# A change to a kernel

A Trainium2 kernel in raw Bass. Each change is traced through the code before it is run; then its result is given, and at the end why.

## The inputs

The reference program's inputs, by name, type and shape:

~~~text
L0_attn_x: float32 [2, 1024, 256]
L0_attn_Wqkv: float32 [256, 768]
L0_attn_Wproj: float32 [256, 256]
L0_attn_lambda_q1: float32 [8]
L0_attn_lambda_k1: float32 [8]
L0_attn_lambda_q2: float32 [8]
L0_attn_lambda_k2: float32 [8]
L0_ffn_w_router: float32 [256]
L0_ffn_wq: float32 [256, 2048]
L0_ffn_bq: float32 [2048]
L0_ffn_wk: float32 [256, 1024]
L0_ffn_bk: float32 [1024]
L0_ffn_wv: float32 [256, 1024]
L0_ffn_bv: float32 [1024]
L0_ffn_wo: float32 [2048, 256]
L0_ffn_w_gate: float32 [256, 1024]
L0_ffn_w_up: float32 [256, 1024]
L0_ffn_w_down: float32 [1024, 256]
L0_ffn_ln1_w: float32 [256]
L0_ffn_ln2_w: float32 [256]
L1_attn_memory: float32 [256, 128]
L1_attn_Wq: float32 [1024, 256]
L1_attn_Wk: float32 [1024, 128]
L1_attn_Wv: float32 [1024, 128]
L1_attn_Wo: float32 [256, 1024]
L1_attn_log_beta: float32 [8]
L1_attn_g_state: float32 [256]
L1_attn_b_state: float32 [256]
L1_attn_g_mem: float32 [128]
L1_attn_b_mem: float32 [128]
L1_ffn_W_fc: float32 [1024, 256]
L1_ffn_W_proj: float32 [256, 1024]
~~~

## The kernel

This version passes the check below. Parts that the changes do not touch are left out, as marked.

~~~python
from contextlib import ExitStack
import numpy as np
import concourse.bass as bass
from concourse import mybir
F32 = mybir.dt.float32
BF16 = mybir.dt.bfloat16
ALU = mybir.AluOpType
ACT = mybir.ActivationFunctionType
AX = mybir.AxisListType
ds = bass.ds
P = 128
B, T, D = 2, 1024, 256
NT = B * T // P
TB = T // P
KC = D // P
GT = 4
NG = NT // GT
LN_EPS = 1e-5
# ... lines 19 to 42 left out
def hold(eng, sem, value, passed):
    eng.wait_ge(sem, value)
    if not isinstance(value, int):
        eng.sem_inc(passed, 1)
class Semaphores:
    def __init__(self, nc, ctx, prefix=""):
        self.nc, self.ctx, self.prefix, self.made = nc, ctx, prefix, []
    def __call__(self, name):
        self.made.append(self.ctx.enter_context(self.nc.semaphore(self.prefix + name)))
        return self.made[-1]
    def clear(self):
        with self.nc.Block() as block:
            @block.gpsimd
            def _(pool):
                for s in self.made:
                    pool.sem_clear(s)
class Count:
    def __init__(self, eng, sem):
        self.eng, self.sem, self.n, self.base = eng, sem, 0, 0
    def step(self, ins):
        ins.then_inc(self.sem, 1)
        self.n += 1
        return ins
    def join(self):
        self.eng.wait_ge(self.sem, self.base + self.n)
    def link(self, ins):
        self.step(ins)
        self.join()
def attention_inputs(nc, K, w_qkv_in, x_in, lam_in):
    X, ident, qk_parts, VA = K.X, K.ident, K.qk_parts, K.VA
    with ExitStack() as ctx:
        sb = lambda n, s, d=F32: ctx.enter_context(nc.sbuf_tensor(n, s, d))
        sem = Semaphores(nc, ctx)
        w = sb("a0_w", [P, KC, 3 * D])
        xn = sb("a0_xn", [P, GT, D])
        xT = sb("a0_xT", [P, KC, GT * P])
        stats = sb("a0_stats", [P, NT, 6])
        mv = sb("a0_mv", [P, NT, 2])
        rstd = sb("a0_rstd", [P, NT])
        mhalf = K.mhalf
# ... lines 83 to 86 left out
        turned = ctx.enter_context(nc.psum_tensor("a0_turned", [P, KC, GT * P], F32))
# ... lines 88 to 90 left out
        s_ident, s_rstd, s_pool, s_dve, s_act = (sem("a0_s_ident"), sem("a0_s_rstd"), sem("a0_s_pool"),
                                                 sem("a0_s_dve"), sem("a0_s_act"))
        s_stat = sem("a0_s_stat")
        s_xn, s_turned, s_xT, s_qk, s_v = sem("a0_s_xn"), sem("a0_s_turned"), sem("a0_s_xT"), sem("a0_s_qk"), sem("a0_s_v")
# ... lines 95 to 97 left out
        block = ctx.enter_context(nc.Block())
# ... lines 99 to 106 left out
            def in_order(g):
                hold(sp, s_lo, 4 * g + 4, K.s_held)
                sp.dma_start(qk_parts.rearrange("j s c t -> c (j s) t")[:, :, ds(g * GT * P, GT * P)],
                             parts[:].rearrange("p j s t -> p (j s) t")).then_inc(s_parts, 16)
                hold(sp, s_parts, 16 * g + 16, K.s_held)
# ... lines 112 to 136 left out
            def in_order(g):
                for j in range(4):
                    hold(pool, s_rest, 4 * g + j + 1, K.s_held)
                    pool.tensor_copy(parts[:, j, 1, :], rest[:, j, :]).then_inc(s_mid, 1)
# ... lines 141 to 147 left out
        def _(dve):
# ... lines 149 to 167 left out
            def normal(g):
                dve.wait_ge(s_turned, g)
                for k in range(GT):
                    dve.tensor_scalar(xn[:, k, :], X[:, ds(g * GT + k, 1), :], mv[:, ds(g * GT + k, 1), 0],
                                      rstd[:, ds(g * GT + k, 1)], ALU.subtract, ALU.mult).then_inc(s_xn, 1)
# ... lines 173 to 191 left out
        def _(act):
            act.wait_ge(s_lame, 1)
            act.activation(lam_s[:, 2:4], lam_s[:, 0:2], ACT.Exp).then_inc(s_lame, 1)
            def in_order(g):
                act.wait_ge(s_turned, g + 1)
                act.wait_ge(s_v, g)
                act.activation(xT[:], turned[:], ACT.Copy).then_inc(s_xT, 1)
                act.wait_ge(s_parts, 16 * g)
                for j in range(4):
                    act.wait_ge(s_qk, 4 * g + j + 1)
                    act.activation(parts[:, j, 0, :], qk_ps[:, j, :], ACT.Copy).then_inc(s_hi, 1)
            in_order(0)
            with act.Fori(1, NG) as g:
                in_order(g)
# ... lines 206 to 232 left out
def attention_heads(nc, K):
# ... lines 234 to 238 left out
    with ExitStack() as ctx:
        sb = lambda n, s, d=F32: ctx.enter_context(nc.sbuf_tensor("a1_" + n, s, d))
        ps = lambda n, s, d=F32: ctx.enter_context(nc.psum_tensor("a1_" + n, s, d))
        sem = Semaphores(nc, ctx, "a1_")
# ... lines 243 to 253 left out
        sq, ms, r = sb("sq", [P, NT, VD0]), sb("ms", [P, NT]), K.rms
        nat, sc, OT, misc = ps("nat", [P, 2, 512]), ps("sc", [P, 3, 512]), ps("OT", [P, T]), ps("misc", [P, 512])
        W, G = K.W_raw, 2 * NWG // H0
# ... lines 257 to 266 left out
        block = ctx.enter_context(nc.Block())
# ... lines 268 to 314 left out
        def _(pool):
# ... lines 316 to 319 left out
            def outputs(h):
# ... lines 321 to 334 left out
            def ternary(h):
# ... lines 336 to 339 left out
                link = lambda ins: (e.step(ins), hold(pool, s_tern, e.base + e.n, K.s_held))
# ... lines 341 to 357 left out
            def period(h):
                if h.next(1).exists():
                    values_of(h.next(1))
                for n in DIAG_CHUNKS:
# ... lines 362 to 364 left out
                    col, last = 0, None
                    for kt, q0, w in PROB_CHUNKS[n]:
                        if q0 == kt * P:
                            v = PT[:, n % 3, :, col:col + P]
                            last = pool.affine_select(out=v, in_=v, compare_op=ALU.is_ge, fill=0.0, base=0,
# ... lines 370 to 386 left out
        def _(dve):
            dve.memset(mpart[:], NEG).then_inc(s_mdve, 1)
            dve.wait_ge(s_mdve, 1)
            def unit_maxima(h, u):
# ... lines 391 to 395 left out
                src = nat[:, u % 2, 0:cnt * w].rearrange("p (a w) -> p a w", a=cnt)
# ... lines 397 to 401 left out
            def split(h):
# ... lines 403 to 416 left out
            def outputs(h):
                dve.wait_ge(s_ons, h.count(2, 2))
                dve.wait_ge(s_tn, h.count(1, 1))
                dve.reciprocal(rec[:], ONS[:, :, :, VD0]).then_inc(s_rec, 1)
                dve.wait_ge(s_rec, h.count(2, 1))
                dve.tensor_scalar(rec[:, :, 2:4], rec[:, :, 2:4], K.neglam[:, 0:1], None, ALU.mult).then_inc(s_rec, 1)
            def squares(h):
                dve.wait_ge(s_sq, h.count(1, 1))
                dve.tensor_reduce(ms[:], sq[:], AX.X, ALU.add).then_inc(s_sum, 1)
                dve.wait_ge(s_sum, h.count(1, 1))
                c = (1.0 - LAMBDA_INIT) ** -2
                dve.tensor_scalar(r[:, :, ds(h.n, 1)].rearrange("p t a -> p (t a)"), ms[:], c / VD0, c * LN_EPS, ALU.mult,
                                  ALU.add).then_inc(s_ms, 1)
            def period(h):
                first, second = h.next(1), h.next(2)
# ... lines 432 to 458 left out
        def _(act):
# ... lines 460 to 467 left out
            def period(h):
                last = h.next(-1)
# ... lines 470 to 489 left out
        def _(pe):
# ... lines 491 to 510 left out
            def maxima(h):
                first, second = h.next(1), h.next(2)
# ... lines 513 to 564 left out
            def period(h):
                last, between = h.next(-1), maxima(h)
# ... lines 567 to 587 left out
            last = Head(0, H0 - 1)
# ... lines 589 to 592 left out
def add_normalised(nc, ctx, K, name, semaphore):
    sb = lambda n, s, d=F32: ctx.enter_context(nc.sbuf_tensor(f"{name}_{n}", s, d))
    sem = lambda n: semaphore(f"{name}_{n}")
    stats, mv, rstd, ys = sb("stats", [P, GT, 6]), sb("mv", [P, GT, 2]), sb("rstd", [P, GT]), sb("ys", [P, GT, D])
    s_stat, s_mv, s_var, s_rstd, s_ys, s_add = (sem("s_stat"), sem("s_mv"), sem("s_var"), sem("s_rstd"), sem("s_ys"),
                                                sem("s_add"))
    class Tail:
        added = s_add
        scaled = s_ys
        def vector(self, dve, y_ps, g, between=None):
            for k in range(GT):
                dve.bn_stats(stats[:, k, :], y_ps[:, k, :]).then_inc(s_stat, 1)
            hold(dve, s_stat, GT * g + GT, K.s_held)
            for k in range(GT):
                dve.bn_aggr(mv[:, k, :], stats[:, k, :]).then_inc(s_mv, 1)
# ... lines 608 to 610 left out
            dve.wait_ge(s_add, g)
            for k in range(GT):
                dve.tensor_scalar(ys[:, k, :], y_ps[:, k, :], mv[:, k, 0:1], rstd[:, k:k + 1], ALU.subtract,
                                  ALU.mult).then_inc(s_ys, 1)
        def gpsimd(self, pool, g):
            hold(pool, s_mv, GT * g + GT, K.s_held)
            hold(pool, s_ys, GT * g, K.s_held)
            pool.tensor_scalar(rstd[:], mv[:, :, 1], LN_EPS, None, ALU.add).then_inc(s_var, 1)
            pool.wait_ge(s_var, g + 1)
            pool.tensor_tensor(rstd[:], rstd[:], K.mhalf[:, 0:GT], ALU.pow).then_inc(s_rstd, 1)
            pool.wait_ge(s_ys, GT * g + GT)
            x = K.X[:, ds(g * GT, GT), :]
            pool.tensor_tensor(x, x, ys[:], ALU.add).then_inc(s_add, 1)
    return Tail()
def attention_output(nc, K):
    DIFF = K.DIFF
    with ExitStack() as ctx:
        sb = lambda n, s, d=F32: ctx.enter_context(nc.sbuf_tensor(n, s, d))
        sem = Semaphores(nc, ctx)
        r = K.rms
        dn = sb("a2_dn", [P, GT, D])
        dT = sb("a2_dT", [P, KC, GT * P])
# ... lines 633 to 644 stand in the diff
            def scaled(g):
                dve.wait_ge(s_turned, g)
                for k in range(GT):
                    dve.tensor_tensor(dn[:, k, :].rearrange("p (h d) -> p h d", h=H0),
                                      DIFF[:, ds(g * GT + k, 1), :, :].rearrange("p t h d -> p (t h) d"),
                                      r[:, ds(g * GT + k, 1), :].rearrange("p t (h a) -> p (t h) a", a=1)
                                      .broadcast_to([P, H0, VD0]), ALU.mult).then_inc(s_dn, 1)
            def in_order(g, last=False):
                if not last:
                    scaled(g + 1)
                dve.wait_ge(s_y, g + 1)
                tail.vector(dve, y_ps, g)
            scaled(0)
            in_order(0)
            with dve.Fori(1, NG - 1) as g:
                in_order(g)
            in_order(NG - 1, last=True)
        @block.gpsimd
        def _(pool):
            def in_order(g):
                tail.gpsimd(pool, g)
            in_order(0)
            with pool.Fori(1, NG) as g:
# ... lines 668 to 680 stand in the diff
                pe.wait_ge(s_dn, GT * g + GT)
                pe.wait_ge(s_dT, g)
                for k in range(GT):
                    for m in range(KC):
                        ins = pe.transpose(turned[:, m, k * P:(k + 1) * P], dn[:, k, m * P:(m + 1) * P], K.ident[:])
                ins.then_inc(s_turned, 1)
            def in_order(g, last=False):
                pe.wait_ge(s_dT, g + 1)
                pe.wait_ge(tail.scaled, GT * g)
                for k in range(GT):
                    for m in range(KC):
                        ins = pe.matmul(y_ps[:, k, :], dT[:, m, k * P:(k + 1) * P], K.w_proj[:, m, :],
                                        start=(m == 0), stop=(m == KC - 1))
# ... lines 694 to 704 stand in the diff
    K.lam_in, K.neglam = sb("lam_in", [P, 4, HD0]), sb("neglam", [P, 1])
    K.QS, K.KS = sb("QS", [P, 3, 2, B * T], BF16), sb("KS", [P, 3, 2, B * T], BF16)
    K.rms = sb("rms", [P, NT, H0])
    K.W_raw = sb("W_raw", [P, 2 * NWG, WG])
    K.s_ffn = ctx.enter_context(nc.semaphore("s_ffn"))
    K.qk_parts = nc.dram_tensor("qk_parts", [4, 3, P, B * T], BF16, kind="Internal").ap()
TOPK = T // 8
S = B * TOPK
# ... lines 713 to 721 left out
def route(nc, K, w):
    HS, ET, SEL = K.HS, K.ET, K.SEL
    with ExitStack() as ctx:
        sb = lambda n, s, d=F32: ctx.enter_context(nc.sbuf_tensor(n, s, d))
        ps = lambda n, s, d=F32: ctx.enter_context(nc.psum_tensor(n, s, d))
        sem = Semaphores(nc, ctx)
        stats, mv, rstd = sb("b0_stats", [P, NT, 6]), sb("b0_mv", [P, NT, 2]), sb("b0_rstd", [P, NT])
# ... lines 729 to 735 left out
        before = sb("b0_before", [P, P])
# ... lines 737 to 744 left out
        (s_st, s_mv, s_rstd, s_hs, s_sc, s_spr, s_srow, s_hit, s_tot, s_sel, s_rank, s_rc, s_e, s_et, s_etc, s_g, s_gc, s_pool,
         s_cst) = (
            sem("b0_" + n) for n in "st mv rstd hs sc spr srow hit tot sel rank rc e et etc g gc pool cst".split())
        brow, s_brow, s_bt = sb("b0_brow", [H1 + KV1, 2, HD1]), sem("b0_brow_s"), sem("b0_bt")
        ctx.callback(sem.clear)
        block = ctx.enter_context(nc.Block())
        @block.sync
        def _(sp):
            load_routed(sp, K, w, ROUTED_LOADS[:1])
            hh = HD1 // 2
            for r0, n, src in ((0, H1, w["bq"]), (H1, KV1, w["bk"])):
                rows = src.rearrange("(h d) -> h d", d=HD1)
                sp.dma_start(brow[r0:r0 + n, 0, :], rows).then_inc(s_brow, 16)
                sp.dma_start(brow[r0:r0 + n, 1, 0:hh], rows[:, hh:HD1]).then_inc(s_brow, 16)
                sp.dma_start(brow[r0:r0 + n, 1, hh:HD1], rows[:, 0:hh]).then_inc(s_brow, 16)
            load_routed(sp, K, w, ROUTED_LOADS[1:])
# ... lines 761 to 835 left out
        def _(act):
            act.wait_ge(s_bt, 1)
            for k, dst in enumerate((K.b_qk, K.b_qk_sw)):
                act.activation(dst[:], r_ps[:, 128 * (k + 1):128 * (k + 1) + H1 + KV1], ACT.Copy).then_inc(s_bt, 1)
            for q in range(4):
                act.wait_ge(s_et, q + 1)
                act.activation(ET[:, 4 * q:4 * q + 4, :], et_ps[:, 4 * q:4 * q + 4, :], ACT.Copy).then_inc(s_etc, 1)
# ... lines 843 to 881 left out
def routed_ffn(nc, K):
    XS, ROPE = K.XS, K.ROPE
    NQ = H1 + KV1
    with ExitStack() as ctx:
        sb = lambda n, s, d=F32: ctx.enter_context(nc.sbuf_tensor(n, s, d))
        ps = lambda n, s, d=F32: ctx.enter_context(nc.psum_tensor(n, s, d))
        sem = Semaphores(nc, ctx)
        sq = sb("b1_sq", [P, B, D])
        rs = sb("b1_rs", [P, B])
        h = sb("b1_h", [P, B, D])
        hT = sb("b1_hT", [P, KC, S])
# ... lines 893 to 907 left out
        y_ps = ps("b1_y", [P, B, D])
# ... lines 909 to 912 left out
        block = ctx.enter_context(nc.Block())
# ... lines 914 to 949 left out
        def _(dve):
# ... lines 951 to 965 left out
            def outputs(g):
                dve.wait_ge(s_o, g + 1)
                dve.tensor_copy(aT[:, 2 * g:2 * g + 2, :].rearrange("p h s -> p (h s)"), o_ps[:]).then_inc(s_oc, 1)
# ... lines 969 to 1042 left out
        def _(pe):
            turn_h(pe, 0)
            pe.wait_ge(s_hT, 1)
            for u in range(NQ):
                if u in (0, H1):
                    pe.wait_ge(K.s_loaded["w_q" if u == 0 else "w_k"], 16)
                W = K.w_q if u < H1 else K.w_k
# ... lines 1050 to 1081 left out
            def turn(g):
                pe.wait_ge(s_pn, g + 1)
                if g >= 1:
                    pe.wait_ge(s_ptc, g)
                for e in range(2):
                    for n in range(3):
                        ins = pe.transpose(t_ps[:, e, n * P:(n + 1) * P], prob[:, g % 2, e, n * P:(n + 1) * P],
                                           K.ident[:])
                ins.then_inc(s_pt, 1)
# ... lines 1091 to 1137 left out
def routed_output(nc, K):
    with ExitStack() as ctx:
        sem = Semaphores(nc, ctx)
        y_ps = ctx.enter_context(nc.psum_tensor("b2_y", [P, 2, GT, D], F32))
        out = ctx.enter_context(nc.sbuf_tensor("b2_out", [P, GT, D], F32))
        s_y, s_o = sem("b2_y_"), sem("b2_o_")
        tail = add_normalised(nc, ctx, K, "b2t", sem)
        ctx.callback(sem.clear)
        block = ctx.enter_context(nc.Block())
        @block.tensor
        def _(pe):
            for g in range(NG):
                if g >= 2:
                    pe.wait_ge(s_o, GT * (g - 1))
                for k in range(GT):
                    t = g * GT + k
                    ins = pe.matmul(y_ps[:, g % 2, k, :], K.ET[:, t, :], K.GX[:, t // TB, :], start=True, stop=True)
                ins.then_inc(s_y, 1)
        @block.vector
        def _(dve):
            for g in range(NG):
                dve.wait_ge(s_y, g + 1)
                dve.wait_ge(tail.scaled, GT * g)
                for k in range(GT):
                    t = g * GT + k
                    dve.scalar_tensor_tensor(out=out[:, k, :], in0=K.HS[:, t, :], scalar=K.NSEL[:, t:t + 1],
                                             in1=y_ps[:, g % 2, k, :], op0=ALU.mult, op1=ALU.add).then_inc(s_o, 1)
                dve.wait_ge(s_o, GT * g + GT)
                tail.vector(dve, out, g)
        @block.gpsimd
        def _(pool):
            for g in range(NG):
                tail.gpsimd(pool, g)
# ... lines 1171 to 1180 left out
    sb = lambda n, s, d=F32: ctx.enter_context(nc.sbuf_tensor(n, s, d))
    K.w_q, K.w_k, K.w_v = sb("w_q", [P, KC, H1 * HD1]), sb("w_k", [P, KC, KV1 * HD1]), sb("w_v", [P, KC, KV1 * HD1])
    K.w_o = sb("w_o", [P, H1 * HD1 // P, D])
    K.w_gate, K.w_up, K.w_down = sb("w_gate", [P, KC, FF1]), sb("w_up", [P, KC, FF1]), sb("w_down", [P, FF1 // P, D])
    K.w_router, K.ln1, K.ln2, K.b_v = sb("w_router", [P, D]), sb("ln1", [P, D]), sb("ln2", [P, D]), sb("b_v", [P, KV1 * HD1])
    K.rope_tab = sb("rope_tab", [P, TB, 2 * HD1])
    K.routed = dict(w_router=K.w_router, ln1=K.ln1, rope_tab=K.rope_tab, w_q=K.w_q, w_k=K.w_k, b_v=K.b_v, w_v=K.w_v, w_o=K.w_o,
                    ln2=K.ln2, w_gate=K.w_gate, w_up=K.w_up, w_down=K.w_down)
    K.s_loaded = {n: ctx.enter_context(nc.semaphore("loaded_" + n)) for n in ROUTED_LOADS}
    K.b_qk, K.b_qk_sw = sb("b_qk", [P, H1 + KV1]), sb("b_qk_sw", [P, H1 + KV1])
    K.HS, K.ET = sb("HS", [P, NT, D]), sb("ET", [P, NT, P])
    K.SCORE, K.SEL, K.NSEL = sb("SCORE", [P, NT]), sb("SEL", [P, NT]), sb("NSEL", [P, NT])
    K.XS, K.GX, K.ROPE = sb("XS", [P, B, D + 1]), sb("GX", [P, B, D]), sb("ROPE", [P, 2, S])
STEPS, H2, HD2, NMEM, MD = 3, 8, 128, 256, 128
MC = NMEM // P
ROUNDS = 3
def memory_products(nc, K, w):
    with ExitStack() as ctx:
        sb = lambda n, s, d=F32: ctx.enter_context(nc.sbuf_tensor("c0_" + n, s, d))
        sem = Semaphores(nc, ctx, "c0_")
        mem, WkT, WvT, WoT, Wq = K.memory, K.WkT, K.WvT, K.WoT, K.Wq
        stats, mv, rstd, mn, mnT = (sb("stats", [P, MC, 6]), sb("mv", [P, MC, 2]), sb("rstd", [P, MC]),
# ... lines 1203 to 1210 left out
        s_st, s_pool, s_rs, s_mn, s_T, s_mT, s_kv, s_kvc, s_pr, s_prc, s_beta, s_trs, s_t = (
            sem(n) for n in "st pool rs mn T mT kv kvc pr prc beta trs t".split())
        ctx.callback(sem.clear)
        block = ctx.enter_context(nc.Block())
        @block.sync
        def _(sp):
            load_memory(sp, K, w)
# ... lines 1218 to 1296 left out
def memory_attention(nc, K):
    NR = ROUNDS
    UNITS = len(UNIT_TILES)
# ... lines 1300 to 1303 left out
    SCORE_BANKS, TURN_BANKS = 3, 2
    LAST = NR + 2
    tile_of, step_of, unit_at, before = UNIT_TILES, [], {}, []
# ... lines 1307 to 1312 left out
    outputs, output_end, k, n, p = {}, [], 0, 0, 0
# ... lines 1314 to 1330 left out
    with ExitStack() as ctx:
        sb = lambda n, s, d=F32: ctx.enter_context(nc.sbuf_tensor("c1_" + n, s, d))
        ps = lambda n, s: ctx.enter_context(nc.psum_tensor("c1_" + n, s, F32))
        sem = Semaphores(nc, ctx, "c1_")
        xs, hT, ys = sb("xs", [P, 2, D]), sb("hT", [P, 2, KC, P]), sb("ys", [P, 2, D])
# ... lines 1336 to 1341 left out
        ystat, ymv, yr, ynm = sb("ystat", [P, 2, 6]), sb("ymv", [P, 2, 2]), sb("yr", [P, 2]), sb("ynm", [P, 2])
        z_ps, T_ps, y_ps, h_ps = ps("z", [P, SCORE_BANKS, 512]), ps("T", [P, TURN_BANKS, 512]), ps("y", [P, 2, 512]), ps("h", [P, 512])
        s_ra, s_rp = [sem(f"ra{r}") for r in range(NR + 1)], [sem(f"rp{r}") for r in range(NR + 1)]
        (s_z, s_zc, s_max, s_first, s_tau0, s_stat, s_chain, s_tau, s_T, s_w, s_xs, s_hps, s_hT, s_y, s_yst, s_yp, s_yr, s_ys,
         s_add) = (sem(n) for n in "z zc max first tau0 stat chain tau T w xs hps hT y yst yp yr ys add".split())
        ctx.callback(sem.clear)
        block = ctx.enter_context(nc.Block())
        def split(i, h):
            return R[:, slot(i), h // 2, :].rearrange("p (n e) -> p n e", e=2)[:, :, h % 2]
# ... lines 1351 to 1361 left out
        def wait_slot(eng, i):
            if step_of[i] == 0 and slot_of[tile_of[i]][1] is not None:
                eng.wait_ge(s_y, finish.index(slot_of[tile_of[i]][1]) + 1)
# ... lines 1365 to 1367 left out
            else:
                eng.wait_ge(s_ra[r], by_act(i, r) + act_heads(i, r).index(h) + 1)
        @block.sync
# ... lines 1371 to 1377 stand in the diff
                tile, step = tile_of[i], step_of[i]
                if step == 0:
                    pe.wait_ge(s_hT, KC * (tile + 1))
                for b in banks:
# ... lines 1382 to 1386 left out
                    for e in range(2):
                        h = 2 * b + e
                        for m in range(2):
                            L, G = (hT[:, tile % 2, m, :], K.M) if step == 0 else (weights(i, h, m), K.G)
                            ins = pe.matmul(z_ps[:, n % SCORE_BANKS, e * NMEM:(e + 1) * NMEM], L, G[:, m, h, :], start=(m == 0), stop=(m == 1))
                    ins.then_inc(s_z, 1)
            def transposes(i, banks):
                for b in banks:
# ... lines 1395 to 1403 left out
                    ins.then_inc(s_T, 1)
            def products(some):
                for k, n in some:
                    i = unit_at[finish[k], STEPS - 1]
                    if n == 0:
                        pe.wait_ge(s_w, 4 * i + 4)
                        if k >= 2:
                            pe.wait_ge(s_ys, k - 1)
                    h, m = divmod(n, MC)
                    ins = pe.matmul(y_ps[:, k % 2, 0:D], weights(i, h, m), K.VO[:, m, h, :], start=(n == 0), stop=(n == 15))
                    if n == 15:
                        ins.then_inc(s_y, 1)
            def turn(tile):
                pe.wait_ge(s_xs, tile + 1)
                if tile >= 1:
                    pe.wait_ge(s_hT, KC * tile)
                for m in range(KC):
                    ins = pe.transpose(h_ps[:, m * P:(m + 1) * P], xs[:, tile % 2, m * P:(m + 1) * P], K.ident[:])
                ins.then_inc(s_hps, 1)
# ... lines 1423 to 1436 left out
        def _(act):
# ... lines 1438 to 1445 left out
            def squares(i):
                for b in range(4):
                    n = 4 * i + b
                    act.wait_ge(s_T, n + 1)
                    act.activation(R[:, slot(i), b, :], T_ps[:, n % TURN_BANKS, :], ACT.Square).then_inc(s_w, 1)
# ... lines 1451 to 1512 left out
        def _(dve):
# ... lines 1514 to 1560 left out
            def next_thresholds(p):
# ... lines 1562 to 1584 left out
                if p - LAST >= 0:
                    last = min(p - LAST, UNITS - 1)
# ... lines 1587 to 1591 left out
            for p in range(FIRST, END):
                first = first_threshold(p - 1) if exists(p - 1) else iter(())
                for r in range(NR):
# ... lines 1595 to 1597 left out
                    if r == 0 and p - 1 in output_end:
                        k = output_end.index(p - 1)
                        dve.wait_ge(s_y, k + 1)
                        dve.bn_stats(ystat[:, k % 2, :], y_ps[:, k % 2, 0:D]).then_inc(s_yst, 1)
                    if r == 1 and p - 1 in output_end:
                        k = output_end.index(p - 1)
                        dve.wait_ge(s_yst, 2 * k + 1)
                        if k >= 2:
                            dve.wait_ge(s_yr, k - 1)
                        dve.bn_aggr(ymv[:, k % 2, :], ystat[:, k % 2, :]).then_inc(s_yst, 1)
                    if r == 1 and p - 2 in output_end:
                        k = output_end.index(p - 2)
                        dve.wait_ge(s_ys, k + 1)
                        dve.tensor_tensor(K.X[:, finish[k], :], K.X[:, finish[k], :], ys[:, k % 2, :], ALU.add).then_inc(s_add, 1)
                    if r == 1 and p + 2 in begin:
# ... lines 1613 to 1615 left out
                        dve.tensor_scalar(xs[:, tile % 2, :], K.X[:, tile, :], K.x_mean[:, tile:tile + 1],
                                          K.x_rstd[:, tile:tile + 1], ALU.subtract, ALU.mult).then_inc(s_xs, 1)
# ... lines 1618 to 1620 left out
                if exists(p):
                    for n, _ in enumerate(largest(p)):
# ... lines 1623 to 1627 left out
UNIT_TILES = (0, 1, 2, 3, 4, 5, 0, 1, 2, 3, 6, 7, 5, 0, 2, 1, 6, 7, 3, 4, 5, 8, 6, 9, 10, 4, 11, 7, 12, 8, 9, 13, 14, 10, 11, 15, 12, 9,
              13, 14, 11, 15, 10, 8, 13, 12, 14, 15)
ROOT_SLOPE, ROOT_AT_0 = 0.5 * 8.0 ** -0.5, 0.5 * 8.0 ** 0.5
# ... lines 1631 to 1637 stand in the diff
def alloc_memory_inputs(nc, ctx, K):
    sb = lambda n, s, d=F32: ctx.enter_context(nc.sbuf_tensor(n, s, d))
    K.memory, K.WkT, K.WvT = sb("memory", [P, MC, MD]), sb("WkT", [P, H2 * HD2]), sb("WvT", [P, H2 * HD2])
    K.WoT, K.Wq = sb("WoT", [P, H2, D]), sb("Wq", [P, H2, D])
    K.g_mem, K.b_mem, K.beta = sb("g_mem", [P, 1]), sb("b_mem", [P, 1]), sb("beta", [P, H2])
    K.s_mem = ctx.enter_context(nc.semaphore("s_mem"))
def load_memory(sp, K, w):
    row = lambda a, n_: a.rearrange("(a n) -> a n", a=1).broadcast_to([P, n_])
    col = lambda a, m=0: a.rearrange("(p a) -> p a", a=1)[m * P:(m + 1) * P, :]
    K.MEM_LOADS = 0
    for dst, src in ((K.memory[:], w["memory"].rearrange("(c p) d -> p c d", p=P)), (K.g_mem[:], col(w["g_mem"])),
# ... lines 1649 to 1651 left out
                     *((dst[:, m:m + 1], col(w[n], m)) for dst, n in ((K.g_state, "g_state"), (K.b_state, "b_state"))
                       for m in range(KC))):
        sp.dma_start(dst, src).then_inc(K.s_mem, 16)
        K.MEM_LOADS += 1
FF3, WG = 1024, 64
HC = FF3 // P
NWG = D * FF3 // P // WG
# ... lines 1659 to 1860 stand in the diff
                     w[name].rearrange("(c p) n -> p c n", p=P)).then_inc(K.s_ffn, 16)
class Shared:
    pass
def sandwich(nc, w, out):
    K = Shared()
    with ExitStack() as ctx:
        sb = lambda n, s, d=F32: ctx.enter_context(nc.sbuf_tensor(n, s, d))
        K.X, K.ident, K.ident_bf, K.mask = (sb("X", [P, NT, D]), sb("ident", [P, P]), sb("ident_bf", [P, P], BF16),
                                            sb("mask", [P, P], BF16))
# ... lines 1870 to 1876 stand in the diff
            alloc_attention(nc, stage, K)
            K.w_proj_in = w["L0_attn_Wproj"]
            attention_inputs(nc, K, w["L0_attn_Wqkv"], w["L0_attn_x"], [w["L0_attn_lambda_" + n] for n in ("q1", "k1", "q2", "k2")])
            attention_heads(nc, K)
            attention_output(nc, K)
        with ExitStack() as stage:
            alloc_routed(nc, stage, K)
# ... lines 1884 to 1887 left out
        with ExitStack() as stage:
            alloc_memory(nc, stage, K)
            with ExitStack() as inputs:
                alloc_memory_inputs(nc, inputs, K)
# ... lines 1892 to 1899 stand in the diff
    from concourse.bass_utils import run_bass_kernel_spmd
    layouts = dict(inputs)
    for n in ("Wk", "Wv", "Wo"):
        layouts[f"L1_attn_{n}T"] = np.asarray(layouts.pop("L1_attn_" + n)).T
# ... lines 1904 to 1914 left out
~~~

## The check

Each version is built for the chip and then run in the instruction-level simulator with its race detector on. The run must end, and the outputs must be finite and agree with the reference within bounds. A version can fail by a data race, a semaphore race, a deadlock, NaN or inf, wrong values, a read of memory that it has not written, or a refusal by the build. The simulator fills memory that was never written with NaN and refuses most reads of bytes that still belong to an earlier tile. The race detector takes semaphore waits and drains, with what follows from them, as order. Queue order serves between TensorE's matmuls and transposes, except in the row-tile case below; on another engine it does not order a compute instruction's write after an earlier compute instruction's read, whatever the distance. It also counts as data races, when nothing orders them, two engines on one PSUM bank and 32-partition quadrant, reads included; two matmuls from different row tiles of one tiling mode into one bank and quadrant; and two Pool instructions in which different Q7 cores both read or both write the same 16 partitions, the cores being counted from each operand's start partition. A wait on an engine's compute instruction covers its earlier compute instructions. Most reads of SBUF or PSUM bytes last written under another tensor's name are refused, padding included.

## Change 1, to the kernel above

~~~diff
--- before.py
+++ after.py
@@ -633,12 +633,18 @@
         turned = ctx.enter_context(nc.psum_tensor("a2_turned", [P, KC, GT * P], F32))
         y_ps = ctx.enter_context(nc.psum_tensor("a2_y", [P, GT, D], F32))
         s_dn, s_turned, s_dT, s_y = sem("a2_dn_"), sem("a2_turned_"), sem("a2_dT_"), sem("a2_y_")
+        s_wT, s_wc = sem("a2_wT_"), sem("a2_wc_")
+        W_T = sb("a2_W_T", [P, 2, 2 * HC * P])
+        w_ps = ctx.enter_context(nc.psum_tensor("a2_w", [P, 4, 512], F32))
+        W1T, W2T = W_T[:, 0].rearrange("p (m f) -> p m f", m=KC), W_T[:, 1].rearrange("p (u d) -> p u d", u=HC)
+        BLOCKS = ((0, 1, 2), (3, 4, 5), (6, 7), ())
         tail = add_normalised(nc, ctx, K, "a2t", sem)
         ctx.callback(sem.clear)
         block = ctx.enter_context(nc.Block())
         @block.sync
         def _(sp):
-            sp.dma_start(K.ternary, K.W_raw[:]).then_inc(K.s_ternary, 16)
+            sp.wait_ge(s_wc, 8)
+            sp.dma_start(K.ternary, W_T[:]).then_inc(K.s_ternary, 16)
             sp.wait_ge(K.s_ternary, 16)
         @block.vector
         def _(dve):
@@ -668,13 +674,18 @@
                 in_order(g)
         @block.scalar
         def _(act):
-            def in_order(g):
+            def copy_d(g):
                 act.wait_ge(s_turned, g + 1)
                 act.wait_ge(s_y, g)
                 act.activation(dT[:], turned[:], ACT.Copy).then_inc(s_dT, 1)
-            in_order(0)
-            with act.Fori(1, NG) as g:
-                in_order(g)
+            copy_d(0)
+            for g in range(NG):
+                if g + 1 < NG:
+                    copy_d(g + 1)
+                for q in BLOCKS[g]:
+                    act.wait_ge(s_wT, q + 1)
+                    dst = W1T[:, :, q * 256:(q + 1) * 256] if q < 4 else W2T[:, 2 * (q - 4):2 * (q - 4) + 2, :]
+                    act.activation(dst, w_ps[:, q % 4, :].rearrange("p (m r) -> p m r", m=2), ACT.Copy).then_inc(s_wc, 1)
         @block.tensor
         def _(pe):
             def turn(g):
@@ -694,11 +705,22 @@
                 ins.then_inc(s_y, 1)
                 if not last:
                     turn(g + 1)
+            w1 = K.W_raw[:, 0:NWG, :].rearrange("p (c g) k -> p c (g k)", c=HC)
+            w2 = K.W_raw[:, NWG:2 * NWG, :].rearrange("p (c g) k -> p c (g k)", c=KC)
+            def turn_weights(q):
+                if q >= 4:
+                    pe.wait_ge(s_wc, q - 3)
+                for a in range(2):
+                    for b in range(2):
+                        src = (w1[:, 2 * q + b, a * P:(a + 1) * P] if q < 4 else
+                               w2[:, b, (2 * (q - 4) + a) * P:(2 * (q - 4) + a + 1) * P])
+                        ins = pe.transpose(w_ps[:, q % 4, (2 * a + b) * P:(2 * a + b + 1) * P], src, K.ident[:])
+                ins.then_inc(s_wT, 1)
             turn(0)
-            in_order(0)
-            with pe.Fori(1, NG - 1) as g:
-                in_order(g)
-            in_order(NG - 1, last=True)
+            for g in range(NG):
+                in_order(g, last=(g == NG - 1))
+                for q in BLOCKS[g]:
+                    turn_weights(q)
 def alloc_attention(nc, ctx, K):
     sb = lambda n, s, d=F32: ctx.enter_context(nc.sbuf_tensor(n, s, d))
     K.VA, K.w_proj, K.DIFF = sb("VA", [P, NT, H0, 2 * VD0]), sb("w_proj", [P, KC, D]), sb("DIFF", [P, NT, H0, VD0])
@@ -1371,7 +1393,7 @@
         def _(sp):
             sp.wait_ge(s_z, 4 * (begin[-1] + 1))
             sp.wait_ge(K.s_ternary, 16)
-            sp.dma_start(K.W_nat[:].rearrange("p n g k -> p (n g) k"), K.ternary).then_inc(K.s_ternary, 16)
+            sp.dma_start(K.W_T[:], K.ternary).then_inc(K.s_ternary, 16)
         @block.tensor
         def _(pe):
             def scores(i, banks):
@@ -1631,7 +1653,7 @@
 RELAX = 0.4
 def alloc_memory(nc, ctx, K):
     sb = lambda n, s, d=F32: ctx.enter_context(nc.sbuf_tensor(n, s, d))
-    K.M = K.W_nat[:].rearrange("p n g k -> p (n g k)").rearrange("p (m h n) -> p m h n", m=2, h=H2)
+    K.M = K.W_T[:].rearrange("p m (h n) -> p m h n", h=H2)
     K.G, K.VO = sb("mem_G", [P, 2, H2, NMEM]), sb("mem_VO", [P, 2, H2, D])
     K.g_state, K.b_state = sb("g_state", [P, KC]), sb("b_state", [P, KC])
     K.x_mean, K.x_rstd = sb("x_mean", [P, NT]), sb("x_rstd", [P, NT])
@@ -1659,202 +1681,204 @@
 RMS3_EPS = float(np.finfo(np.float32).eps)
 THRESHOLD = 0.5 + 2.0 ** -9
 TERN_STEPS = 16
-def turned_weights(nc, K):
-    with ExitStack() as ctx:
-        sb = lambda n, s, d=F32: ctx.enter_context(nc.sbuf_tensor("d0_" + n, s, d))
-        sem = Semaphores(nc, ctx, "d0_")
-        W = K.W_nat
-        stats, mv, rstd = sb("stats", [P, NT, 6]), K.ffn_mv, K.ffn_rstd
-        turned = ctx.enter_context(nc.psum_tensor("d0_turned", [P, 8, 512], F32))
-        s_T, s_c, s_st, s_pool = (sem(n) for n in "T c st pool".split())
-        ctx.callback(sem.clear)
-        block = ctx.enter_context(nc.Block())
-        @block.scalar
-        def _(act):
-            for q in range(8):
-                act.wait_ge(s_T, q + 1)
-                if q < 4:
-                    act.activation(K.W1T[:, :, q * 256:(q + 1) * 256], turned[:, q, :].rearrange("p (m r) -> p m r", m=KC),
-                                   ACT.Copy).then_inc(s_c, 1)
-                else:
-                    act.activation(K.W2T[:, 2 * (q - 4):2 * (q - 4) + 2, :], turned[:, q, :].rearrange("p (u r) -> p u r", u=2),
-                                   ACT.Copy).then_inc(s_c, 1)
-        @block.gpsimd
-        def _(pool):
-            c = Count(pool, s_pool)
-            pool.wait_ge(s_st, 2 * NT)
-            c.link(pool.tensor_scalar(rstd[:], mv[:, :, 1], LN_EPS, None, ALU.add))
-            c.link(pool.tensor_tensor(rstd[:], rstd[:], K.mhalf[:], ALU.pow))
-        @block.vector
-        def _(dve):
-            for t in range(NT):
-                dve.bn_stats(stats[:, t, :], K.X[:, t, :]).then_inc(s_st, 1)
-            dve.wait_ge(s_st, NT)
-            for t in range(NT):
-                dve.bn_aggr(mv[:, t, :], stats[:, t, :]).then_inc(s_st, 1)
-        @block.tensor
-        def _(pe):
-            pe.wait_ge(K.s_ternary, 32)
-            w1 = W[:, 0].rearrange("p (c g) k -> p c (g k)", c=HC)
-            w2 = W[:, 1].rearrange("p (c g) k -> p c (g k)", c=KC)
-            for q in range(4):
-                for m in range(KC):
-                    for r in range(2):
-                        ins = pe.transpose(turned[:, q, (2 * m + r) * P:(2 * m + r + 1) * P], w1[:, 2 * q + r, m * P:(m + 1) * P],
-                                           K.ident[:])
-                ins.then_inc(s_T, 1)
-            for q in range(4):
-                for u in range(2):
-                    for m in range(KC):
-                        ins = pe.transpose(turned[:, 4 + q, (2 * u + m) * P:(2 * u + m + 1) * P],
-                                           w2[:, m, (2 * q + u) * P:(2 * q + u + 1) * P], K.ident[:])
-                ins.then_inc(s_T, 1)
 def ternary_ffn(nc, K, out):
+    H2BUFS = 4
     with ExitStack() as ctx:
         sb = lambda n, s, d=F32: ctx.enter_context(nc.sbuf_tensor("d1_" + n, s, d))
         sem = Semaphores(nc, ctx, "d1_")
         ps = lambda n, s: ctx.enter_context(nc.psum_tensor("d1_" + n, s, F32))
-        mv, rstd = K.ffn_mv, K.ffn_rstd
+        xstat, xmv, xr = sb("xstat", [P, GT, 6]), sb("xmv", [P, GT, 2]), sb("xr", [P, GT])
         xn, xT = sb("xn", [P, GT, D]), sb("xT", [P, KC, GT * P])
-        r, hT, h2, acc = sb("r", [P, 2, 512]), sb("hT", [P, HC, 512]), sb("h2", [P, 2, 512]), sb("acc", [P, 512])
-        ones, rs, y = sb("ones", [P, 1]), sb("rs", [P, GT]), sb("y", [P, GT, D])
+        r, hT, h2, acc = sb("r", [P, 3, 512]), sb("hT", [P, HC, 512]), sb("h2", [P, H2BUFS, 512]), sb("acc", [P, 512])
+        ystat, ymv, yr, ys = sb("ystat", [P, GT, 6]), sb("ymv", [P, GT, 2]), sb("yr", [P, GT]), sb("ys", [P, GT, D])
+        ones = sb("ones", [P, 1])
         turned, h_ps, y_ps, ms_ps = ps("turned", [P, KC, 512]), ps("h", [P, 3, 512]), ps("y_", [P, GT, D]), ps("ms", [P, 512])
-        s_xn, s_T, s_xT, s_h, s_r, s_sq, s_h2, s_acc, s_y, s_ms, s_rs, s_ysc, s_out, s_cst = (
-            sem(n) for n in "xn T xT h r sq h2 acc y ms rs ysc out cst".split())
-        tail = add_normalised(nc, ctx, K, "d1t", sem)
+        (s_cst, s_xst, s_xmv, s_xv, s_xr, s_xn, s_T, s_xT, s_h, s_r, s_sq, s_h2, s_acc, s_y, s_ms, s_yst, s_ymv, s_yv, s_yc, s_yr,
+         s_ys, s_add, s_out) = (sem(n) for n in "cst xst xmv xv xr xn T xT h r sq h2 acc y ms yst ymv yv yc yr ys add out".split())
         block = ctx.enter_context(nc.Block())
+        LAST = NG - 1
+        factors = lambda g: ((0, GT),) if g < LAST else ((0, GT - 1), (GT - 1, GT))
         @block.sync
         def _(sp):
             rows = out.rearrange("b (t p) d -> p (b t) d", p=P)
-            def in_order(g):
-                hold(sp, tail.added, g + 1, K.s_held)
-                sp.dma_start(rows[:, ds(g * GT, GT), :], K.X[:, ds(g * GT, GT), :]).then_inc(s_out, 16)
-            in_order(0)
-            with sp.Fori(1, NG) as g:
-                in_order(g)
-            sp.wait_ge(s_out, 16 * NG)
+            for g in range(NG):
+                for n, (a, b) in enumerate(factors(g)):
+                    sp.wait_ge(s_add, g + n + 1)
+                    sp.dma_start(rows[:, g * GT + a:g * GT + b, :], K.X[:, g * GT + a:g * GT + b, :]).then_inc(s_out, 16)
+            sp.wait_ge(s_out, 16 * (NG + 1))
         @block.gpsimd
         def _(pool):
+            def x_root(g):
+                pool.wait_ge(s_xmv, GT * g + GT)
+                pool.wait_ge(s_xn, GT * g)
+                pool.tensor_scalar(xr[:], xmv[:, :, 1], LN_EPS, None, ALU.add).then_inc(s_xv, 1)
+                pool.wait_ge(s_xv, g + 1)
+                pool.tensor_tensor(xr[:], xr[:], K.mhalf[:, 0:GT], ALU.pow).then_inc(s_xr, 1)
+            def y_root(g, n):
+                a, b = factors(g)[n]
+                pool.wait_ge(s_yv, g + n + 1)
+                pool.tensor_scalar(yr[:, a:b], yr[:, a:b], LN_EPS * RMS3_EPS, None, ALU.add).then_inc(s_yc, 1)
+                pool.wait_ge(s_yc, g + n + 1)
+                pool.tensor_tensor(yr[:, a:b], yr[:, a:b], K.mhalf[:, a:b], ALU.pow).then_inc(s_yr, 1)
+            def add(g, a, b):
+                pool.wait_ge(s_ys, GT * g + b)
+                x = K.X[:, g * GT + a:g * GT + b, :]
+                pool.tensor_tensor(x, x, ys[:, a:b, :], ALU.add).then_inc(s_add, 1)
             pool.memset(ones[:], 1.0).then_inc(s_cst, 1)
-            def in_order(g):
+            x_root(0)
+            x_root(1)
+            for g in range(NG):
+                if g > 0:
+                    y_root(g - 1, 0)
                 for u in range(1, HC):
                     pool.wait_ge(s_h2, HC * g + u + 1)
                     if u >= 2:
                         pool.wait_ge(s_acc, (HC - 1) * g + u - 1)
-                    pool.tensor_tensor(acc[:], acc[:], h2[:, u % 2, :], ALU.add).then_inc(s_acc, 1)
-                pool.wait_ge(s_rs, 2 * g + 1)
-                pool.tensor_tensor(rs[:], rs[:], K.mhalf[:, 0:GT], ALU.pow).then_inc(s_rs, 1)
-                tail.gpsimd(pool, g)
-            in_order(0)
-            with pool.Fori(1, NG) as g:
-                in_order(g)
+                    pool.tensor_tensor(acc[:], acc[:], h2[:, u % H2BUFS, :], ALU.add).then_inc(s_acc, 1)
+                    if g > 0 and u == 3:
+                        add(g - 1, 0, GT)
+                if g + 2 < NG:
+                    x_root(g + 2)
+            y_root(LAST, 0)
+            y_root(LAST, 1)
+            add(LAST, 0, GT - 1)
         @block.vector
         def _(dve):
-            def normal(g):
-                dve.wait_ge(s_T, g)
+            def row_stats(g):
                 for k in range(GT):
-                    dve.tensor_scalar(xn[:, k, :], K.X[:, ds(g * GT + k, 1), :], mv[:, ds(g * GT + k, 1), 0],
-                                      rstd[:, ds(g * GT + k, 1)], ALU.subtract, ALU.mult).then_inc(s_xn, 1)
-            def squares(g):
-                dve.wait_ge(s_y, g)
+                    dve.bn_stats(xstat[:, k, :], K.X[:, g * GT + k, :]).then_inc(s_xst, 1)
+                dve.wait_ge(s_xst, GT * g + GT)
+                for k in range(GT):
+                    dve.bn_aggr(xmv[:, k, :], xstat[:, k, :]).then_inc(s_xmv, 1)
+            def normal(g, k):
+                if k == 0:
+                    dve.wait_ge(s_xr, g + 1)
+                    dve.wait_ge(s_T, g)
+                dve.tensor_scalar(xn[:, k, :], K.X[:, g * GT + k, :], xmv[:, k, 0:1], xr[:, k:k + 1], ALU.subtract,
+                                  ALU.mult).then_inc(s_xn, 1)
+            def square(g, u):
+                dve.wait_ge(s_r, HC * g + u + 1)
+                if u == 0:
+                    dve.wait_ge(s_y, GT * g)
+                dve.tensor_tensor(hT[:, u, :], h_ps[:, u % 3, :], r[:, u % 3, :], ALU.mult).then_inc(s_sq, 1)
+            def y_stats(g, a, b):
+                for k in range(a, b):
+                    dve.wait_ge(s_y, GT * g + k + 1)
+                    dve.bn_stats(ystat[:, k, :], y_ps[:, k, :]).then_inc(s_yst, 1)
+                dve.wait_ge(s_yst, GT * g + b)
+                for k in range(a, b):
+                    dve.bn_aggr(ymv[:, k, :], ystat[:, k, :]).then_inc(s_ymv, 1)
+            def factor(g, n):
+                a, b = factors(g)[n]
+                dve.wait_ge(s_ms, g + 1)
+                dve.wait_ge(s_ymv, GT * g + b)
+                dve.scalar_tensor_tensor(yr[:, a:b], ms_ps[:, a:b], LN_EPS / FF3, ymv[:, a:b, 1], ALU.mult,
+                                         ALU.add).then_inc(s_yv, 1)
+            def scaled(g, n, a, b):
+                dve.wait_ge(s_yr, g + n + 1)
+                dve.wait_ge(s_add, g)
+                for k in range(a, b):
+                    dve.tensor_scalar(ys[:, k, :], y_ps[:, k, :], ymv[:, k, 0:1], yr[:, k:k + 1], ALU.subtract,
+                                      ALU.mult).then_inc(s_ys, 1)
+            row_stats(0)
+            for k in range(GT):
+                normal(0, k)
+            row_stats(1)
+            for g in range(NG):
                 for u in range(HC):
-                    dve.wait_ge(s_r, HC * g + u + 1)
-                    dve.tensor_tensor(hT[:, u, :], r[:, u % 2, :], r[:, u % 2, :], ALU.mult).then_inc(s_sq, 1)
-            def outputs(g):
-                dve.wait_ge(s_y, g + 1)
-                dve.wait_ge(s_ms, g + 1)
-                dve.tensor_scalar(rs[:], ms_ps[:, 0:GT], 1.0 / FF3, RMS3_EPS, ALU.mult, ALU.add).then_inc(s_rs, 1)
-                dve.wait_ge(s_rs, 2 * g + 2)
-                dve.wait_ge(tail.scaled, GT * g)
-                for k in range(GT):
-                    dve.tensor_scalar(y[:, k, :], y_ps[:, k, :], rs[:, k:k + 1], None, ALU.mult).then_inc(s_ysc, 1)
-                dve.wait_ge(s_ysc, GT * g + GT)
-                tail.vector(dve, y, g)
-            normal(0)
-            def in_order(g):
-                normal(g + 1)
-                squares(g)
-                outputs(g)
-            in_order(0)
-            with dve.Fori(1, NG - 1) as g:
-                in_order(g)
-            squares(NG - 1)
-            outputs(NG - 1)
+                    square(g, u)
+                    if g == 0 and u < GT:
+                        normal(1, u)
+                    if g > 0 and u == 0:
+                        factor(g - 1, 0)
+                    if g > 0 and u == 2:
+                        scaled(g - 1, 0, 0, 2)
+                    if g > 0 and u == 3:
+                        scaled(g - 1, 0, 2, 4)
+                if g + 2 < NG:
+                    row_stats(g + 2)
+                if g < LAST:
+                    y_stats(g, 0, 2)
+                if g + 2 < NG:
+                    for k in range(GT):
+                        normal(g + 2, k)
+                if g < LAST:
+                    y_stats(g, 2, GT)
+            for n, (a, b) in enumerate(factors(LAST)):
+                y_stats(LAST, a, b)
+                factor(LAST, n)
+                if n == 0:
+                    scaled(LAST, 0, a, b)
+            scaled(LAST, 1, GT - 1, GT)
+            dve.wait_ge(s_ys, GT * NG)
+            dve.wait_ge(s_add, NG)
+            x = K.X[:, NT - 1, :]
+            dve.tensor_tensor(x, x, ys[:, GT - 1, :], ALU.add).then_inc(s_add, 1)
         @block.scalar
         def _(act):
             def copy_x(g):
                 act.wait_ge(s_T, g + 1)
                 act.wait_ge(s_h, HC * g)
                 act.activation(xT[:], turned[:], ACT.Copy).then_inc(s_xT, 1)
-            def hidden(g):
+            copy_x(0)
+            for g in range(NG):
                 act.wait_ge(s_ms, g)
                 for u in range(HC + 1):
                     if u < HC:
                         act.wait_ge(s_h, HC * g + u + 1)
-                        if u >= 2:
-                            act.wait_ge(s_sq, HC * g + u - 1)
-                        act.activation(r[:, u % 2, :], h_ps[:, u % 3, :], ACT.Relu).then_inc(s_r, 1)
+                        act.wait_ge(s_sq, HC * g + max(u - 2, 0))
+                        act.activation(r[:, u % 3, :], h_ps[:, u % 3, :], ACT.Relu).then_inc(s_r, 1)
                     if u >= 1:
                         n = u - 1
                         act.wait_ge(s_sq, HC * g + n + 1)
-                        if n >= 3:
-                            act.wait_ge(s_acc, (HC - 1) * g + n - 2)
-                        act.activation(h2[:, n % 2, :] if n else acc[:], hT[:, n, :], ACT.Square).then_inc(s_h2, 1)
-            copy_x(0)
-            def in_order(g):
-                hidden(g)
-                copy_x(g + 1)
-            in_order(0)
-            with act.Fori(1, NG - 1) as g:
-                in_order(g)
-            hidden(NG - 1)
+                        if n > H2BUFS:
+                            act.wait_ge(s_acc, (HC - 1) * g + n - H2BUFS)
+                        act.activation(h2[:, n % H2BUFS, :] if n else acc[:], hT[:, n, :], ACT.Square).then_inc(s_h2, 1)
+                if g < LAST:
+                    copy_x(g + 1)
         @block.tensor
         def _(pe):
             def turn(g):
-                pe.wait_ge(s_xn, GT * g + GT)
                 pe.wait_ge(s_xT, g)
                 for k in range(GT):
+                    pe.wait_ge(s_xn, GT * g + k + 1)
                     for m in range(KC):
                         ins = pe.transpose(turned[:, m, k * P:(k + 1) * P], xn[:, k, m * P:(m + 1) * P], K.ident[:])
                 ins.then_inc(s_T, 1)
             def first(g):
                 pe.wait_ge(s_xT, g + 1)
                 for u in range(HC):
-                    pe.wait_ge(s_r, HC * g + max(u - 2, 0))
+                    pe.wait_ge(s_sq, HC * g + max(u - 2, 0))
                     for m in range(KC):
                         ins = pe.matmul(h_ps[:, u % 3, :], K.W1T[:, m, u * P:(u + 1) * P], xT[:, m, :], start=(m == 0),
                                         stop=(m == KC - 1))
                     ins.then_inc(s_h, 1)
             def second(g):
-                pe.wait_ge(s_ysc, GT * g)
-                pe.wait_ge(s_sq, HC * g + HC)
+                pe.wait_ge(s_ys, GT * g)
                 for k in range(GT):
                     for u in range(HC):
+                        if k == 0:
+                            pe.wait_ge(s_sq, HC * g + u + 1)
                         ins = pe.matmul(y_ps[:, k, :], hT[:, u, k * P:(k + 1) * P], K.W2T[:, u, :], start=(u == 0),
                                         stop=(u == HC - 1))
-                ins.then_inc(s_y, 1)
-                pe.wait_ge(s_acc, (HC - 1) * (g + 1))
-                pe.wait_ge(s_rs, 2 * g)
-                for k in range(GT):
-                    ins = pe.matmul(ms_ps[:, k:k + 1], acc[:, k * P:(k + 1) * P], ones[:], start=True, stop=True)
-                ins.then_inc(s_ms, 1)
+                    ins.then_inc(s_y, 1)
+                    if k == 1:
+                        pe.wait_ge(s_acc, (HC - 1) * (g + 1))
+                        pe.wait_ge(s_yv, g)
+                        for n in range(GT):
+                            ins = pe.matmul(ms_ps[:, n:n + 1], acc[:, n * P:(n + 1) * P], ones[:], start=True, stop=True)
+                        ins.then_inc(s_ms, 1)
             pe.wait_ge(s_cst, 1)
+            pe.wait_ge(K.s_ternary, 32)
             turn(0)
-            def in_order(g):
+            for g in range(NG):
                 first(g)
-                turn(g + 1)
+                if g < LAST:
+                    turn(g + 1)
                 second(g)
-            in_order(0)
-            with pe.Fori(1, NG - 1) as g:
-                in_order(g)
-            first(NG - 1)
-            second(NG - 1)
-def alloc_ffn(nc, ctx, K):
-    sb = lambda n, s, d=F32: ctx.enter_context(nc.sbuf_tensor(n, s, d))
-    K.W1T, K.W2T = sb("W1T", [P, KC, FF3]), sb("W2T", [P, HC, D])
-    K.ffn_mv, K.ffn_rstd = sb("ffn_mv", [P, NT, 2]), sb("ffn_rstd", [P, NT])
 def alloc_ffn_inputs(nc, ctx, K):
-    K.W_nat = ctx.enter_context(nc.sbuf_tensor("W_nat", [P, 2, NWG, WG], F32))
+    K.W_T = ctx.enter_context(nc.sbuf_tensor("W_T", [P, 2, 2 * HC * P], F32))
+    K.W1T, K.W2T = K.W_T[:, 0].rearrange("p (m f) -> p m f", m=KC), K.W_T[:, 1].rearrange("p (u d) -> p u d", u=HC)
 def load_ffn(sp, K, w):
     for n, (name, c) in enumerate((("W_fc", HC), ("W_proj", KC))):
         sp.dma_start(K.W_raw[:, n * NWG:(n + 1) * NWG, :].rearrange("p (c g) k -> p c (g k)", c=c),
@@ -1870,7 +1894,7 @@
         K.mhalf = sb("mhalf", [P, NT])
         K.s_held = ctx.enter_context(nc.semaphore("s_held"))
         K.s_ternary = ctx.enter_context(nc.semaphore("s_ternary"))
-        K.ternary = nc.dram_tensor("ternary", [P, 2 * NWG, WG], F32, kind="Internal").ap()
+        K.ternary = nc.dram_tensor("ternary", [P, 2, 2 * HC * P], F32, kind="Internal").ap()
         part = lambda prefix: {n[len(prefix):]: a for n, a in w.items() if n.startswith(prefix)}
         K.w_memory, K.w_ffn = part("L1_attn_"), part("L1_ffn_")
         with ExitStack() as stage:
@@ -1892,8 +1916,6 @@
                 memory_products(nc, K, K.w_memory)
             memory_attention(nc, K)
         with ExitStack() as stage:
-            alloc_ffn(nc, stage, K)
-            turned_weights(nc, K)
             ternary_ffn(nc, K, out)
 def kernel(**inputs):
     import concourse.bacc as bacc
~~~

### Trace

1. Hunks, in order.
 - `attention_output`: adds `s_wT`, `s_wc`, `W_T` [P,2,2048], `w_ps` [P,4,512], `BLOCKS`. The `K.ternary` store now takes `W_T` after `s_wc` 8. The ACT and PE loops are unrolled, with weight transposes and copies between groups.
 - `memory_attention`: the reload goes to `K.W_T`.
 - `alloc_memory`: `K.M` is a view of `K.W_T`.
 - `turned_weights` and `alloc_ffn` are removed.
 - `ternary_ffn`: statistics, the root, LN folding, `r` 3-deep, `h2` 4-deep, per-`k` `s_y`, and all loops unrolled.
 - `K.ternary` gets a new shape.

2. PSUM and SBUF in `attention_output`. `turned` takes 2 banks, `y_ps` 4 x 1 KiB = 2, `w_ps` 4, for a total of 8, which fits. `W_T` adds 16 KiB of SBUF; the full total cannot be formed from printed lines. The following `ternary_ffn` loses 16 KiB of `W1T`/`W2T` and gains only a few KiB.

3. Are the weight blocks right? NWG = 32. `w1` is [P,8,256] and `w2` is [P,2,1024]. For q<4, block (a,b) is `w1[:, 2q+b, a*P:...]` at column (2a+b)*128. The copy puts it at `W1T[:, a, q*256+b*128...]`, the same layout as the removed code. For q>=4 it lands in `W2T[:, 2(q-4)+a, b*128...]`, also the same. Eight copies cover 2 x 2048 elements, so the store reads nothing unwritten.

4. Can PE and ACT deadlock there, or share a `w_ps` bank? PE q=4 reuses bank 0 and waits `s_wc` 1, the copy of q=0; q=7 waits 4, the copy of q=3. ACT order is copy_d(0), copy_d(1), q0-2, copy_d(2), q3-5, copy_d(3), q6-7. PE `in_order(1)` needs `s_dT` 2, and copy_d(1) needs `s_turned` 2 and `s_y` 1, both issued in PE `in_order(0)`. PE q=6 needs `s_wc` 3, which comes before copy_d(3). It advances. `turned` is guarded by `s_dT`, and `dT` by `act.wait_ge(s_y, g)`.

5. The reload: SP waits `s_z` 4*(begin[-1]+1), so the step-0 matmuls reading `K.M` are done. It then waits `s_ternary` 16 before reading DRAM. PE later holds on `pe.wait_ge(K.s_ternary, 32)`, the full count. `K.M`, `W1T` and `W2T` are views of one tensor `W_T`, so the names agree. 2048 = 8*256 fits `h n`. The call of `alloc_ffn_inputs` is left out; the old `turned_weights` read its tensor in this last stage.

6. The removed block's statistics: `row_stats(1)` rewrites `xmv`, read by `normal(0,k)`. `dve.wait_ge(s_xst, 8)` waits on later DVE instructions and so covers the normals. Pool's read of `xmv` is covered by `s_xr` 1. `x_root(1)` rewrites `xr` after `s_xn` 4. Closed. The same holds for g+2 = 2 and 3.

7. `h_ps` and `r`, three slots. Relu(3) at g=0 waits `s_sq` 1, so square(0) has left slot 0; PE `first` for u=3 also waits `s_sq` 1. At g=1, u=0 both wait 8. ACT and DVE never read one bank together, since square(u) follows `s_r` of relu(u) and relu(u+3) follows square(u). `h_ps` in PSUM and `r` in SBUF are one PSUM input, which is legal.

8. `h2`, four slots: n=5 reuses slot 1 and waits `s_acc` 7g+1, the add of u=1; n=7 waits 7g+3. Across groups, `act.wait_ge(s_ms, g)` follows PE's `s_acc` 7g. `hT` rewriting at g=1 waits `s_y` 4, and `s_r` 9 covers ACT's older squares.

9. Values: scaling y by s=(ms/1024+e)^-1/2 and then normalising equals (y-mean)*(var+LN_EPS*(ms/1024+e))^-1/2. `factor` forms var+ms*LN_EPS/FF3 and `y_root` adds LN_EPS*RMS3_EPS. The algebra is right.

10. Does the new loop hang? At g=1 DVE square(1,0), then factor(0,0) needs `s_ms` 1 and `s_ymv` 4. Pool y_root(0,0) gives `s_yr` 1, and scaled runs after squares 2 and 3. Pool's `add(0,...)` at u=3 waits `s_ys` 4; ACT reaches n=5 with `s_acc` 8 already given. PE `second(1)` needs `s_ys` 4. At the end `s_yv` reaches 5, `s_yr` 5 and `s_add` 5; SP waits 4 and 5. No cycle.

11. `y_ps` banks against the new per-`k` count. `y_ps` is [P,GT,D] in F32, so each k holds 256*4 = 1024 bytes: k=0 and k=1 fill one 2 KiB bank, k=2 and k=3 the next. `second(g)` now does `ins.then_inc(s_y, 1)` after each k. `y_stats` does `dve.wait_ge(s_y, GT * g + k + 1)` and then `dve.bn_stats(ystat[:, k, :], y_ps[:, k, :])`. At g=0, k=0 DVE is released at `s_y` 1, while PE goes straight to the k=1 matmuls writing bytes 1024-2047 of the same bank. Is there a PE wait between? For k=1 the loop has no wait, because `s_sq` is tested only for k==0, and the `s_acc`/`s_yv` waits come after k=1's matmuls. Nothing orders the two.

12. Could timing keep them apart at g=0? `row_stats(2)` delays DVE there, but that is no order. For g=LAST there is no such delay: after square(3,7), DVE runs `y_stats(LAST, 0, 3)` and reads k=0 once `s_y` is 13, just as PE starts k=1. The same happens with k=2 read (`s_y` 15) against k=3 written. All 128 partitions are involved, hence all quadrants. The Trainium skill's PSUM page says a TensorE write and a VectorE read on one bank and quadrant collide even at disjoint columns, and that the hardware does not arbitrate. The split `factors(LAST)` repeats the fault: `scaled(LAST, 0, 0, 3)` reads k=2 with no wait for `s_y` 16.

13. Remaining places: `ms_ps` has its own bank, and its rewrite waits `s_yv` g. `turned` is guarded by `s_xT`. `K.X` row tile 15 is added by DVE alone, after `s_add` 4, and its store waits 5.

14. Weighing: the weight turning, the reload and the folded normalisation hold up. The unordered PE write and DVE read in one `y_ps` bank exist on every schedule and overlap in real time in the last group. The forecast is a PSUM bank conflict reported as a data race in `ternary_ffn`.

Verdict before the run: it fails with a data race (chance of passing: 7 in 100).

### Result

The version failed with a data race.

~~~text
PsumBankConflict: PSUM bank conflict (core 0): DVE READ(d1_y_) and the earlier PE WRITE(d1_y_) both use PSUM bank 5, partitions 0-31, and nothing orders them: the earlier instruction is PE instruction #5596 and engine DVE is only synchronized with PE instructions through #5588.
Prior Instruction I-19087 :  PE Matmult out=[dt.float32@d1_y__set+256:[[1024, 128], [1, 256]]] in=[dt.float32@W_T_set+3840:[[4096, 128], [1, 256]], dt.float32@d1_hT_set+3712:[[4096, 128], [1, 128]]] start_tensor_calc=False stop_tensor_calc=True tile_size=(128, 128) tile_position=(0, 0)  update:S[d1_y]++1
Current Instruction I-18641 : DVE BNStats wait:S[d1_y]>=1 out=[dt.float32@d1_ystat_set:[[24, 128], [1, 6]]] in=[dt.float32@d1_y__set:[[1024, 128], [1, 256]]]  update:S[d1_yst]++1
~~~

## Trying a fix

Step 11 found it: PE #5596 is the last k=1 matmul (`d1_y_` +256), released DVE knows only #5588, the end of k=0, and both use bank 5. Step 12 adds the second pair. `y_stats` must wait for both tiles of a bank.

~~~diff
--- before.py
+++ after.py
@@ -1764,5 +1764,5 @@
             def y_stats(g, a, b):
                 for k in range(a, b):
-                    dve.wait_ge(s_y, GT * g + k + 1)
+                    dve.wait_ge(s_y, GT * g + 2 * (k // 2) + 2)
                     dve.bn_stats(ystat[:, k, :], y_ps[:, k, :]).then_inc(s_yst, 1)
                 dve.wait_ge(s_yst, GT * g + b)
~~~

The waits become 4g+2 for k=0 and 1, and 4g+4 for k=2 and 3, so every read of a `y_ps` bank follows its last write; `scaled(LAST, 0, 0, 3)` inherits 16. PE needs nothing from the held `y_stats`: `s_yv` g comes from the earlier `factor(g - 1, 0)`, and the `s_acc` chain needs only earlier squares. No cycle or space arises. A later fault hidden by this early stop remains the main risk. Chance of passing: 89 in 100.

The patched version passed the check.

The passing run confirms that the missing order in `y_ps` was the fault in `ternary_ffn`; the patched version was not run on a chip. The patch cures it. It gives up, in every group, reading k=0 while PE writes k=1 and reading k=2 while PE writes k=3, which the rule forbids; k=0 and k=1 may still be read while PE writes the other bank. The forecast's "needs only earlier squares" is too narrow: Pool's `y_root(g - 1, 0)` and `add(g - 1, 0, GT)` also wait for `s_yv` and `s_ys`, both raised earlier on DVE.

## Why change 1 failed

The deciding rule comes from the message and the Trainium skill's PSUM page: two engines on one bank and quadrant need an order, even at disjoint columns. The removed code raised `s_y` once, after all four k, so no DVE read of `y_ps` could begin while PE still wrote that group. A chip is harmed whenever the accesses overlap: the page gives `PSUM_COLLISION` and wrong data.

The trace in hindsight. Step 11 decided it. Step 14's "overlap in real time in the last group" is a timing guess, not run; the missing order suffices, and the report came from group 0. Step 12's second pair, k=2 read against k=3 written, is a real fault by the code, though the message does not name it; the patched version orders it as well. That version keeps the weight turning, reload, folded normalisation and handshakes of steps 3 to 10, so its pass settles those doubts for the simulator. It also settles for the build what steps 2 and 5 left open, the space total and the left-out call of `alloc_ffn_inputs`.

To carry over. When one semaphore increment after a group of matmuls is split into one per slice so that another engine can start earlier, compute which slices share a 2 KiB PSUM bank and a 32-partition quadrant. Order each access to such a slice after the matmuls into that bank and quadrant that could still be running, or order those matmuls after the access, or put the later slice in another bank or quadrant.
